# A change to a kernel

A Trainium2 kernel in raw Bass. Each change is traced through the code before it is run; then its result is given, and at the end why.

## The inputs

From the reference program:

~~~python
kernel_name = 'mk_vit_tower_d1_tok_img768_r4_92568a'
~~~

The reference program's inputs, by name, type and shape:

~~~text
x: float32 [16, 3, 64, 64]
L0_tok_W0: float32 [64, 48]
L0_tok_b0: float32 [64]
L0_tok_W1: float32 [64, 192]
L0_tok_b1: float32 [64]
L0_tok_W2: float32 [64, 768]
L0_tok_b2: float32 [64]
L0_tok_Wf: float32 [192, 192]
L0_tok_bf: float32 [192]
L0_tok_idx0: int32 [4096]
L0_tok_idx1: int32 [1024]
L0_tok_idx2: int32 [256]
L0_attn_w_inp: float32 [1, 192, 576]
L0_attn_b_inp: float32 [576]
L0_attn_w_out: float32 [1, 192, 192]
L0_attn_b_out: float32 [192]
L0_attn_omega: float32 [16, 16]
L0_ffn_v_w: float32 [192]
L0_ffn_v_b: float32 []
L0_ffn_gate_w: float32 [192, 8]
L0_ffn_gate_b: float32 [8]
L0_ffn_w1: float32 [8, 192, 768]
L0_ffn_b1: float32 [8, 768]
L0_ffn_w2: float32 [8, 768, 192]
L0_ffn_b2: float32 [8, 192]
L0_ffn_out_w: float32 [2, 192]
L0_ffn_out_b: float32 [192]
L0_ffn_bk_scale: float32 [192]
~~~

## The kernel

This version passes the check below. Parts that the changes do not touch are left out, as marked.

~~~python
from contextlib import ExitStack
import numpy as np
import concourse.bass as bass
from concourse import mybir
F32, F32R, BF16 = mybir.dt.float32, mybir.dt.float32r, mybir.dt.bfloat16
U32, I32 = mybir.dt.uint32, mybir.dt.int32
ALU = mybir.AluOpType
ACT = mybir.ActivationFunctionType
AX = mybir.AxisListType.X
P = 128
B, T, D = 16, 256, 192
NT = B * T // P
TJ = T // P
KH = D // 2
EMB = 64
H, DH, NF = 12, 16, 16
HW = NF + 1
VW = DH + 1
GH = 4
NG = H // GH
HC = H // 2
NE, FF = 8, 768
GP = 5 * (NE + 1)
# ... lines 24 to 29 stand in the diff
EPS_F, EPS_LN = 1e-6, 1e-5
UNITS = B
UF = NE * FF // UNITS
UT = UF // P
V_MAX, FEAT_CLAMP = 3.0, 10.0
def upsampling(n_in):
    pos = (np.arange(T, dtype=np.float32) + np.float32(0.5)) * np.float32(n_in / T) - np.float32(0.5)
    pos = np.clip(pos, 0.0, n_in - 1).astype(np.float32)
    i0 = np.floor(pos).astype(np.int32)
    i1 = np.minimum(i0 + 1, n_in - 1)
    w = (pos - i0).astype(np.float32)
    a = np.zeros((n_in, T), np.float32)
    np.add.at(a, (i0, np.arange(T)), np.float32(1) - w)
    np.add.at(a, (i1, np.arange(T)), w)
    return a
def wait_apart(eng, sem, value):
    eng.wait_ge(sem, value)
    eng.nop(nofuse=True)
def tokens_block(nc, a, keep, c, h_dram, x2_dram, tbl_dram):
    with ExitStack() as ctx:
        sb = lambda n, s, d=F32: ctx.enter_context(nc.sbuf_tensor("t_" + n, s, d))
        sem = lambda n: ctx.enter_context(nc.semaphore(n))
        ident_r, ew1 = keep["ident_r"], keep
        ident, made = ident_r[:].bitcast(F32), sb("made", [P, P])
        lent = keep["w2s"][:].rearrange("p n u d -> p (n u d)").bitcast(F32)
        at = [0]
        def borrow(rows, *shape):
            n = int(np.prod(shape))
            at[0] += n
            names = "abcd"[:len(shape)]
            return lent[0:rows, at[0] - n:at[0]].rearrange(f"p ({' '.join(names)}) -> p {' '.join(names)}",
# ... lines 61 to 63 left out
        r0 = borrow(P, TJ, B, 64)
        t1 = borrow(96, B, 2, 64)
        hs = borrow(P, B, TJ, D)
        idx = sb("idx", [P, 42], U32)
        g0 = sb("g0", [P, TJ, 16, 48])
        g1 = sb("g1", [P, 8, B, 12])
        g2 = sb("g2", [P, 2, B, 48])
        r1 = sb("r1", [P, B, 8, 12])
        w1 = sb("w1", [96, 2, EMB])
        w2 = sb("w2", [48, 16, EMB])
        bias = sb("bias", [P, 3])
        up2 = sb("up2", [P, TJ, 16])
        top = sb("top", [P, B, EMB])
        wf02 = sb("wf02", [P, D])
        wf1 = sb("wf1", [EMB + 1, D])
        o1 = sb("o1", [EMB + 1, B * 64])
        mix = sb("mix", [P, B, D])
        early = mix[:].rearrange("p b d -> p (b d)")[0:KH]
# ... lines 82 to 88 stand in the diff
        raw_a, raw_b = raw[:, 0], raw[:, 1]
        bank = [ctx.enter_context(nc.psum_tensor(f"tk{i}", [P, 512], F32)) for i in range(8)]
        idx_in, params_in, up1_in, top_in = sem("idx_in"), sem("params_in"), sem("up1_in"), sem("top_in")
        got1, got2, got0 = sem("got1"), sem("got2"), [sem(f"got0_{t}") for t in range(TJ)]
        const_ready, zeros_ready = sem("ident_ready"), sem("zeros_ready")
        regrouped0, regrouped1, up2_spread = sem("regrouped0"), sem("regrouped1"), sem("up2_spread")
        group_done, group_out = sem("group_done"), [sem("group_out_v"), sem("group_out_a")]
        att_in, omega_zero, omega_ready = sem("att_in"), sem("omega_zero"), sem("omega_ready")
        const_made, const_shaped, const_cut, eps_ready = sem("const_made"), sem("const_shaped"), sem("const_cut"), sem("eps_ready")
        h_out = c["h_out"]
        raw_in, w1_high, w1_low = [sem(f"raw_in{n}") for n in range(RING)], sem("w1_high"), sem("w1_low")
        pad_id_ready, pads_ready, pads_out = sem("pad_id_ready"), sem("pads_ready"), sem("pads_out")
        block = ctx.enter_context(nc.Block())
        groups = [("t2", k) for k in range(8)] + [("t1", k) for k in range(4)] + \
            [("p2", 0), ("p1", 0), ("p1", 1), ("fold", 0), ("fold", 1)] + [("mix", k) for k in range(8)]
        for t in range(TJ):
            groups += [("t0", 4 * t + k) for k in range(4)] + [("h", 8 * t + k) for k in range(8)]
        number = {g: n for n, g in enumerate(groups)}
        def wait_out(eng, *which):
            for par in range(2):
                n = [number[g] for g in which if number[g] % 2 == par]
                if n:
                    eng.wait_ge(group_out[par], max(n) // 2 + 1)
        @block.sync
        def _(sp):
            sp.dma_start(idx[:], a["idx"].bitcast(U32)).then_inc(idx_in, 16)
            for dst, src in ((w2[:], a["w2"]), (w1[:], a["w1"]), (bias[:], a["tok_b"]), (up2[:], a["up2"]),
                             (wf02[0:EMB], a["wf"][0:EMB]), (wf02[EMB:P], a["wf"][2 * EMB:]),
                             (wf1[0:EMB], a["wf"][EMB:2 * EMB]), (wf1[EMB:EMB + 1], a["bf"])):
# ... lines 118 to 126 stand in the diff
                    sp.wait_ge(omega_zero, 1)
                    for h in range(HC):
                        sp.dma_start(omega[h * NF:(h + 1) * NF, h, 0:NF], a["omega_t"]).then_inc(att_in, 16)
                    sp.dma_start(wqk_t, a["wqk_t"]).then_inc(att_in, 16)
                    for dst, src in ((c["wqkv"][:, :, 2 * H * HW:], a["wv"]), (c["w_out"][:], a["w_out"]), (c["w_gate"][:], a["w_gate"])):
                        for rows in (slice(0, KH), slice(KH, KH + 1)):
                            sp.dma_start(dst[rows], src[rows]).then_inc(att_in, 16)
                if e >= RING:
                    sp.wait_ge(w1_low, 2 * (e - RING + 1))
# ... lines 136 to 141 stand in the diff
                    b = slice(4 * q, 4 * q + 4)
                    wait_out(sp, ("h", 8 * t + 2 * q), ("h", 8 * t + 2 * q + 1))
                    sp.dma_start(h_half[:, b, t], hs[:, b, t]).then_inc(h_out[1 + q if t else 0], 16)
            sp.wait_ge(pads_out, 32)
        @block.gpsimd
        def _(pool):
            nc.gpsimd.memset(made[:], 0.0).then_inc(const_ready, 1)
            pool.wait_ge(const_ready, 1)
            nc.gpsimd.affine_select(out=made[:], in_=made[:], compare_op=ALU.not_equal, fill=1.0, base=0,
# ... lines 151 to 157 stand in the diff
                                        in_offset=bass.IndirectOffsetOnAxis(ap=idx[:, col:col + 1], axis=0)
                                        ).then_inc(done, 16)
            for j in range(2):
                gather(g2[:, j].rearrange("p b q -> p (b q)"), a["x2"], 40 + j, got2)
            pool.wait_ge(const_ready, 3)
            pool.wait_ge(pad_id_ready, 1)
# ... lines 164 to 176 stand in the diff
            g.memset(c["minus_half"][:], -0.5).then_inc(const_made, 1)
            g.iota(c["eight"][:], [[1, NE]], base=0, channel_multiplier=0,
                   allow_small_or_imprecise_dtypes=True).then_inc(const_made, 1)
            g.iota(c["region"][:], [[REGION, NE]], base=0, channel_multiplier=0,
                   allow_small_or_imprecise_dtypes=True).then_inc(const_made, 1)
            g.iota(keep["entry"][:, :, :, 0].bitcast(I32), [[0, 2], [P, TJ]], base=-T, channel_multiplier=1).then_inc(const_made, 1)
            pool.wait_ge(const_made, 9)
            causal, before, ones, block_mask, own_head = shaped
            half = HC * NF // 2
            g.affine_select(out=causal[:], in_=causal[:], compare_op=ALU.is_ge, fill=0.0, base=0,
                            pattern=[[1, P]], channel_multiplier=-1).then_inc(const_shaped, 1)
            g.affine_select(out=before[:], in_=before[:], compare_op=ALU.is_gt, fill=0.0, base=0,
                            pattern=[[1, P]], channel_multiplier=-1).then_inc(const_shaped, 1)
            g.affine_select(out=block_mask[:], in_=block_mask[:], compare_op=ALU.is_ge, fill=0.0, base=0,
                            pattern=[[-NF, HC], [0, VW]], channel_multiplier=1).then_inc(const_shaped, 1)
            g.affine_select(out=own_head[:, 0:1], in_=own_head[:, 0:1], compare_op=ALU.is_gt, fill=0.0, base=half,
                            pattern=[[0, 1]], channel_multiplier=-1).then_inc(const_shaped, 1)
            g.affine_select(out=own_head[:, 1:2], in_=own_head[:, 1:2], compare_op=ALU.is_ge, fill=0.0, base=-half,
                            pattern=[[0, 1]], channel_multiplier=1).then_inc(const_shaped, 1)
            pool.wait_ge(const_shaped, 5)
            g.affine_select(out=block_mask[:], in_=block_mask[:], compare_op=ALU.is_gt, fill=0.0, base=NF,
                            pattern=[[NF, HC], [0, VW]], channel_multiplier=-1).then_inc(const_cut, 1)
            pool.wait_ge(const_cut, 1)
            for tile in keep["sums"]:
                g.memset(tile[:], 0.0).then_inc(const_cut, 1)
            g.iota(keep["tile_no"][:], [[1, NTILE]], base=0, channel_multiplier=0,
# ... lines 203 to 205 left out
        def _(pe):
            pe.wait_ge(const_ready, 3)
            for n, (what, k) in enumerate(groups):
# ... lines 209 to 232 left out
                elif what == "fold":
                    rows = KH + k
                    pe.wait_ge(att_in, 16 * (HC + 7))
                    pe.wait_ge(omega_ready, 1)
                    for m in range(4):
                        last = pe.matmul(ps[0:rows, m * HC * HW:(m + 1) * HC * HW], wqk_t[:, m, k * KH:k * KH + rows],
                                         omega.rearrange("d h f -> d (h f)"), start=True, stop=True)
                elif what == "mix":
                    if k == 0:
                        wait_out(pe, ("p2", 0), ("p1", 0), ("p1", 1))
                        pe.wait_ge(top_in, 16)
                        pe.wait_ge(zeros_ready, 2)
# ... lines 245 to 265 left out
        def copy_out(eng, par, copy, add_bias, scale, weights):
            for n, (what, k) in enumerate(groups):
# ... lines 268 to 275 left out
                if what == "t0" and k % 4 == (par - number[("t0", k - k % 4)]) % 2:
                    t, half = k // 4, slice(8 * par, 8 * par + 8)
                    if t == 0:
                        eng.wait_ge(params_in, 16 * 8)
                        copy(r0[:, par, :, 48:], up2[:, par].unsqueeze(1).broadcast_to([P, B, 16])).then_inc(up2_spread, 1)
# ... lines 281 to 288 left out
                elif what == "p2":
                    eng.wait_ge(params_in, 16 * 8)
                    eng.wait_ge(zeros_ready, 1)
                    ins = add_bias(top[EMB:P, :, 48:], ps[EMB:P, 0:B * 16].rearrange("e (b t) -> e b t", b=B), bias[EMB:P, 2:3])
                elif what == "p1":
                    eng.wait_ge(params_in, 16 * 8)
                    ins = add_bias(o1[0:EMB, k * 512:(k + 1) * 512], ps[0:EMB, :], bias[0:EMB, 1:2])
                elif what == "fold":
                    ins = scale(c["wqkv"][0:KH + k, k, 0:2 * H * HW], ps[0:KH + k, 0:2 * H * HW], float(DH) ** -0.25)
                elif what == "mix":
                    ins = copy(mix[:, 2 * k:2 * k + 2].rearrange("p b d -> p (b d)"), ps[:, 0:2 * D])
                elif what == "t0":
                    t, n4 = k // 4, k % 4
                    ins = copy(fine[0:EMB, 4 * n4:4 * n4 + 4, t * P:(t + 1) * P], ps[0:EMB, :].rearrange("q (b p) -> q b p", b=4))
                else:
                    t, n2 = k // 8, k % 8
                    if k < 2:
                        eng.wait_ge(w1_low, 2 * NE)
                    ins = copy(hs[:, 2 * n2:2 * n2 + 2, t], ps[:, 0:2 * D].rearrange("p (b d) -> p b d", b=2))
                ins.then_inc(group_out[par], 1)
        @block.vector
        def _(dve):
# ... lines 311 to 317 stand in the diff
                dve.wait_ge(w1_high, 2 * e + 1)
                dve.tensor_tensor(w1l[:, e], raw_a[:, e % RING], w1h[:, e].bitcast(F32), ALU.subtract).then_inc(w1_low, 1)
                dve.wait_ge(w1_high, 2 * e + 2)
                dve.tensor_tensor(w1s[EMB:P, e], raw_b[EMB:P, e % RING], w1s[EMB:P, e].bitcast(F32), ALU.subtract
                                  ).then_inc(w1_low, 1)
            def low_and_omega(e):
                low_parts(e)
                if e == NE - 1:
                    dve.wait_ge(att_in, 16 * (HC + 7))
                    dve.tensor_reduce(omega_sum, omega[:, :, 0:NF], AX, ALU.add).then_inc(omega_zero, 1)
                    dve.wait_ge(omega_zero, 2)
                    dve.tensor_scalar(omega[:, :, NF], omega_sum, 0.5, None, ALU.mult).then_inc(omega_ready, 1)
            copy_out(dve, 0, lambda o, i: dve.tensor_copy(o, i),
                     lambda o, i, s: dve.tensor_scalar(o, i, s, None, ALU.add),
                     lambda o, i, f: dve.tensor_scalar(o, i, f, None, ALU.mult), low_and_omega)
        @block.scalar
        def _(act):
            def high_parts(e):
# ... lines 336 to 341 left out
def attention_programs(nc, a, keep, c, sem, h_dram, out, x2_dram, tbl_dram):
    ident_r, count, pot = keep["ident_r"], keep["count"], keep["pot"]
    ident = ident_r[:].bitcast(F32)
    w2s = keep["w2s"]
    out_tokens = out[0:B * T].rearrange("(b j p) d -> b p j d", j=TJ, p=P)
    x2_tokens = x2_dram[0:B * T].rearrange("(b j p) d -> b p j d", j=TJ, p=P)
    NP = H // 2
    CF = HC * NF
    CV = HC * VW
    with ExitStack() as ctx:
        sb = lambda n, s, d=F32: ctx.enter_context(nc.sbuf_tensor("a_" + n, s, d))
        raw = sb("raw", [P, UT, D])
        ps = lambda n, s: ctx.enter_context(nc.psum_tensor("a_" + n, s, F32))
        causal, before, block_mask, own_head = (c[n] for n in ("causal", "before", "block_mask", "own_head"))
        eps_col, eight, region, minus_half = (c[n] for n in ("eps_col", "eight", "region", "minus_half"))
        slot, entry, ones = keep["slot"], keep["entry"], keep["ones"]
        wqkv, w_out, w_gate, h_out = c["wqkv"], c["w_out"], c["w_gate"], c["h_out"]
        hb = sb("hb", [P, 4, TJ, D])
# ... lines 360 to 366 stand in the diff
        top = sb("top", [P, 2 * H])
        top_k = small[:, 11 * TJ:11 * TJ + 1]
        shift = sb("shift", [P, 2 * H])
        feat = [sb(f"feat{j}", [P, 2 * H, NF]) for j in range(TJ)]
        split = [sb(f"split{j}", [P, 2 * H, 3, NF], F32R) for j in range(TJ)]
        values = sb("values", [P, 2, TJ * H + 1, VW])
        qb_t = sb("qb_t", [CF, NP, TJ, 2, P], F32R)
        kf_t = sb("kf_t", [CF, NP, T], F32R)
        qf_t = sb("qf_t", [CF, 2, P])
        state = sb("state", [CF, 2, CV])
        masked_both = sb("masked", [P, 2, GH, P])
        masked = [masked_both[:, i] for i in range(2)]
# ... lines 379 to 385 stand in the diff
        gap, prob, total = (columns(n, 1) for n in (8, 9, 10))
        pick, sel = sb("pick", [P, 2, TJ, NE]), sb("sel", [P, 2, TJ, NE])
        chosen = sb("chosen", [P, TJ, NE], BF16)
        slot_e = sb("slot_e", [P, TJ, NE])
        slot_f = small[:, 12 * TJ:14 * TJ].rearrange("p (a b) -> p a b", a=2)
        FA, FB = ps("fa", [P, 1024]), ps("fb", [P, 1024])
        R = [FA[:, 0:512], FA[:, 512:1024], FB[:, 0:512], FB[:, 512:1024]]
        S = [ps(f"s{i}", [P, GH, P]) for i in range(2)]
        AB = ps("ab", [P, 512])
        M = ps("misc", [P, 512])
        names = """setup h_in xn_ready xnT_done xnT_out qk_done v_done v_out top_done shift_done
            feat_raw exp_done hi_ready lo_ready qT_done kT_done qf_done qT_out kT_out qf_out state_done state_out
            s_done s_out av_done att_ready attT_done attT_out proj_done h2_ready xn2_ready xn2T_done xn2T_out logit_done
            logit_out found gap_ready prob_ready picked chosen_ready counted slots_ready prefix_done place_step rows_ready
            scattered h2_stored x2_stored cleared tail rstd1_ready rstd2_ready norm_step att_step
            raw_in high low""".split()
        s = {n: sem("b_" + n) for n in names}
        SPARE = 4 * P - 2 * VW
# ... lines 404 to 416 left out
        def sync(sp):
            def load_h(b):
                sp.dma_start(hb[:, b % 4], h_dram[:, bass.ds(b, 1)].rearrange("p b (j d) -> p (b j) d", j=TJ)
                             ).then_inc(s["h_in"], 16)
            def emit(i, one, two, tail, choice):
# ... lines 422 to 430 left out
                if one:
                    if not (fixed(i) and i == 0):
                        wait_apart(sp, s["low"], i)
                    sp.dma_start(raw[:], a["ew2"][:, bass.ds(i, 1)].rearrange("k u f d -> k (u f) d")).then_inc(s["raw_in"], 16)
                if tail:
                    wait_apart(sp, s["h2_ready"], i - 1)
                    sp.dma_start(out_tokens[bass.ds(i - 2, 1)].rearrange("b p j d -> (b p) j d"),
                                 hb[:, (i + 2) % 4]).then_inc(s["h2_stored"], 16)
                    wait_apart(sp, s["xn2_ready"], i - 1)
                    rows = x2_tokens[bass.ds(i - 2, 1)].rearrange("b p j d -> (b p) j d")
                    sp.dma_start(rows[:, :, 0:D], xn2[:]).then_inc(s["x2_stored"], 16)
                    sp.dma_start(rows[:, :, D:XW], xn2[:, :, P:D]).then_inc(s["x2_stored"], 16)
# ... lines 443 to 448 left out
        def gpsimd(pool):
            g = nc.gpsimd
            g.memset(values[:, :, 0:TJ * H, DH:VW], 1.0).then_inc(s["setup"], 1)
# ... lines 452 to 457 left out
            def rstd(ready, b, mv, out, sem_name, count):
                wait_apart(pool, s[sem_name], count)
                g.tensor_scalar(var_eps[ready][:], mv[:, :, 1], EPS_LN, None, ALU.add).then_inc(s[ready], 1)
                pool.wait_ge(s[ready], 2 * b + 1)
                g.tensor_tensor(out[:], var_eps[ready][:], minus_half[:], ALU.pow).then_inc(s[ready], 1)
# ... lines 463 to 466 left out
                    g.tensor_tensor(split[j][:, own, c], feat[j][:, own], split[j][:, own, 0].bitcast(F32), ALU.subtract
                                    ).then_inc(s["lo_ready"], 1)
            rstd("rstd1_ready", 0, mv, rstd1, "norm_step", 4)
            def emit(i, one, two, tail, choice):
                if tail:
                    rstd("rstd2_ready", i - 2, mv2, rstd2, "tail", 5 * (i - 2) + 4)
                if one:
                    low_part(i, 0)
                    wait_apart(pool, s["high"], i + 1)
                    v = lambda c: w2s[:, bass.ds(i, 1), :, c * D:(c + 1) * D].rearrange("k u f d -> k (u f) d")
                    g.tensor_tensor(v(1), raw[:], v(0).bitcast(F32), ALU.subtract).then_inc(s["low"], 1)
                    if not (fixed(i) and i == B - 1):
                        rstd("rstd1_ready", i + 1, mv, rstd1, "norm_step", 5 * (i + 1) + 4)
                    low_part(i, 1)
                if choice:
                    if not fixed(i) or i >= 4:
                        pool.wait_ge(s["scattered"], 64 * (i - 3))
                    wait_apart(pool, s["rows_ready"], 3 * (i - 2))
# ... lines 485 to 491 stand in the diff
        def beside(o):
            first = AB[:, o:o + 2 * VW].rearrange("p (n v) -> p n v", v=VW)
            part, seg, col = first.ap
            return bass.AP(tensor=first.tensor, offset=first.offset, ap=[part, (SPARE - o, 2), seg, col])
        def tensor(pe):
            def keep_busy(n):
                for _ in range(n):
                    pe.matmul(S[0][:].rearrange("p h t -> p (h t)"), ident_r[:],
                              keep["w1h"][:].rearrange("p u f -> p (u f)")[:, 0:4 * P], start=True, stop=True)
            keep_busy(24)
            pe.wait_ge(s["setup"], 4)
            pe.wait_ge(s["cleared"], 1)
            def turn(dst, src, n=KH):
                for c in range(2):
                    for j in range(TJ):
                        last = pe.transpose(dst[0:KH, c * T + j * P:c * T + (j + 1) * P],
                                            src[:, j, c * KH:(c + 1) * KH], ident[:])
                return last
            def emit(i, one, two, tail, choice):
# ... lines 511 to 529 left out
                def average(n):
# ... lines 531 to 535 left out
                    o = j * 2 * P + g * GH * VW
                    pe.wait_ge(s["s_out"], 6 * b + n + 1)
                    for r in range(GH):
                        h = j * H + g * GH + r
                        own_and_zeros = values[:, (i + 1) % 2, h:TJ * H + 1:TJ * H - h]
                        last = pe.matmul(beside(o + r * VW), masked[n % 2][:, r],
                                         own_and_zeros.unsqueeze(1).broadcast_to([P, 2, 2, VW]),
# ... lines 543 to 570 left out
                if choice:
# ... lines 572 to 578 left out
                    for j in range(TJ):
                        pe.matmul(all_of, ones[:], count[:, j].unsqueeze(1).broadcast_to([P, TJ, NE]), start=False, stop=False)
# ... lines 581 to 622 left out
                if tail:
# ... lines 624 to 627 left out
                    for j in range(TJ):
                        for c in range(2):
                            last = pe.matmul(M[:, 2 * CV + j * GP:2 * CV + (j + 1) * GP].rearrange("p (n e) -> p n e", e=NE + 1),
                                             xn2_t[0:KH + c, c, j * P:(j + 1) * P],
                                             w_gate[0:KH + c, c].unsqueeze(1).broadcast_to([KH + c, GP // (NE + 1), NE + 1]),
# ... lines 633 to 659 left out
                if one:
                    pe.wait_ge(s["qT_out"], TJ * i + 1)
                    for c in range(2):
                        last = pe.transpose(FA[0:CF, NP * P + c * P:NP * P + (c + 1) * P],
                                            feat[1][:, c * HC:(c + 1) * HC].rearrange("p h f -> p (h f)"), ident[:])
                    last.then_inc(s["qf_done"], 1)
                    turn_queries(1)
                if one:
# ... lines 668 to 672 left out
                    for c in range(2):
                        last = pe.matmul(M[0:CF, c * CV:(c + 1) * CV], feat[0][:, H + c * HC:H + (c + 1) * HC].rearrange("p h f -> p (h f)"),
                                         values[:, i % 2, c * HC:(c + 1) * HC].rearrange("p h v -> p (h v)"),
# ... lines 676 to 678 left out
        def scalar(act):
            def emit(i, one, two, tail, choice):
                b = i - 1
                def features(j):
# ... lines 683 to 685 left out
                    act.activation(feat[j][:], feat[j][:], ACT.Identity, bias=eps_col[:, 0:1]).then_inc(s["exp_done"], 1)
# ... lines 687 to 690 left out
                    for n, at in ((0, slice(0, 3, 2)), (1, slice(0, 2))):
                        own = slice(n * H, (n + 1) * H)
                        act.copy(split[j][:, own, at], feat[j][:, own].unsqueeze(2).broadcast_to([P, H, 2, NF])
# ... lines 694 to 700 left out
                def queries_out(j):
# ... lines 702 to 704 left out
                    for r in range(2):
                        last = act.activation(qb_t[:, :, j, r], FA[0:CF, 0:NP * P].rearrange("p (n t) -> p n t", n=NP),
                                              ACT.Copy, scale=own_head[:, r:r + 1])
# ... lines 708 to 711 left out
                if one:
# ... lines 713 to 715 left out
                    act.copy(w2s[:, bass.ds(i, 1), :, 0:D].rearrange("k u f d -> k (u f) d"), raw[:]).then_inc(s["high"], 1)
# ... lines 717 to 738 left out
        def vector(dve):
            v = nc.vector
            v.memset(count[:], 0.0).then_inc(s["cleared"], 1)
            def norm_stats(src, stats, mv, sem_name, b):
                for j in range(TJ):
                    v.bn_stats(stats[:, j], src[:, j]).then_inc(s[sem_name], 1)
                wait_apart(dve, s[sem_name], 5 * b + 2)
                for j in range(TJ):
                    v.bn_aggr(mv[:, j], stats[:, j]).then_inc(s[sem_name], 1)
            def norm_apply(src, mv, rstd, dst, sem_name, done, rstd_ready, b):
                dve.wait_ge(s[rstd_ready], 2 * (b + 1))
                for j in range(TJ):
                    v.tensor_scalar(dst[:, j], src[:, j], mv[:, j, 0:1], rstd[:, j:j + 1], ALU.subtract, ALU.mult
                                    ).then_inc(s[done if j else sem_name], 1)
            def bc(ap, n):
                return ap.unsqueeze(2).broadcast_to([P, ap.shape[1], n])
            def stats1(b):
                wait_apart(dve, s["h_in"], 16 * (b + 1))
                norm_stats(hb[:, b % 4], stats, mv, "norm_step", b)
            def apply1(b):
# ... lines 759 to 761 left out
                norm_apply(hb[:, b % 4], mv, rstd1, xn, "norm_step", "xn_ready", "rstd1_ready", b)
            def feature_scores(i, j):
# ... lines 764 to 766 left out
                v.tensor_reduce(top[:], sc[:, :, 0:NF], AX, ALU.max).then_inc(s["top_done"], 1)
                dve.wait_ge(s["top_done"], n + 1)
                v.tensor_reduce(top_k[:], top[:, H:], AX, ALU.max).then_inc(s["top_done"], 1)
                v.tensor_tensor(shift[:, 0:H], sc[:, 0:H, NF], top[:, 0:H], ALU.add).then_inc(s["top_done"], 1)
                dve.wait_ge(s["top_done"], n + 3)
                v.tensor_scalar(shift[:, H:], sc[:, H:, NF], top_k[:, 0:1], None, ALU.add).then_inc(s["top_done"], 1)
# ... lines 773 to 776 left out
                v.tensor_tensor(feat[j][:], sc[:, :, 0:NF], bc(shift[:], NF), ALU.subtract).then_inc(s["shift_done"], 1)
            def mask(i, n):
# ... lines 779 to 781 left out
                v.tensor_tensor(masked[n % 2], S[n % 2][:], causal[:].unsqueeze(1).broadcast_to([P, GH, P]), ALU.mult
# ... lines 783 to 818 left out
            def take_state(b):
# ... lines 820 to 822 left out
                v.tensor_tensor(state[:], M[0:CF, 0:2 * CV].rearrange("p (c x) -> p c x", c=2),
                                block_mask[:].rearrange("p h v -> p (h v)").unsqueeze(1).broadcast_to([CF, 2, CV]),
                                ALU.mult).then_inc(s["state_out"], 1)
            def normalise(b):
                ab = AB[:].rearrange("p (j x) -> p j x", j=TJ)[:, :, 0:H * VW].rearrange("p j (h v) -> p j h v", v=VW)
# ... lines 828 to 830 left out
                v.tensor_scalar(by_j, ab[:, :, :, DH], EPS_F * NF, None, ALU.add).then_inc(s["att_step"], 1)
# ... lines 832 to 838 left out
                v.tensor_tensor(att[:].rearrange("p j (h d) -> p j h d", d=DH), ab[:, :, :, 0:DH],
                                by_j.unsqueeze(3).broadcast_to([P, TJ, H, DH]), ALU.mult
                                ).then_inc(s["att_ready"], 1)
            def project(b):
# ... lines 843 to 847 left out
                norm_stats(h2, stats2, mv2, "tail", b)
            def norm2(b):
# ... lines 850 to 852 left out
                norm_apply(h2, mv2, rstd2, xn2, "tail", "xn2_ready", "rstd2_ready", b)
            def top_two(b):
# ... lines 855 to 862 left out
                v.tensor_scalar(pot[:, bass.ds(b, 1)].rearrange("p b j -> p (b j)"), lg[:, :, NE], -V_MAX, V_MAX,
                                ALU.max, ALU.min).then_inc(s["logit_out"], 1)
            def choose(b):
                dve.wait_ge(s["found"], 4 * b + 4)
                v.tensor_tensor(pick[:], eight[:].unsqueeze(1).unsqueeze(1).broadcast_to([P, 2, TJ, NE]),
                                where[:, :, 0:2].rearrange("p j k -> p k j").unsqueeze(3).broadcast_to([P, 2, TJ, NE]),
# ... lines 869 to 871 left out
            def place(b):
                n = 4 * b
                dve.wait_ge(s["prefix_done"], b + 1)
                v.tensor_tensor(slot_e[:], M[:, 0:TJ * NE].rearrange("p (j e) -> p j e", j=TJ),
                                region[:].unsqueeze(1).broadcast_to([P, TJ, NE]), ALU.add).then_inc(s["slots_ready"], 1)
# ... lines 877 to 880 left out
                v.tensor_tensor(sel[:], pick[:], slot_e[:].unsqueeze(1).broadcast_to([P, 2, TJ, NE]), ALU.mult
# ... lines 882 to 885 left out
                v.reciprocal(entry[:, 0, :, 1], total[:]).then_inc(s["place_step"], 1)
                dve.wait_ge(s["place_step"], n + 2)
                v.tensor_reduce(slot_f[:], sel[:], AX, ALU.add).then_inc(s["place_step"], 1)
                v.tensor_scalar(entry[:, :, :, 0].bitcast(I32), entry[:, :, :, 0].bitcast(I32), float(T), None, ALU.add
# ... lines 890 to 892 left out
                v.tensor_tensor(entry[:, 1, :, 1], prob[:], entry[:, 0, :, 1], ALU.mult).then_inc(s["rows_ready"], 1)
# ... lines 894 to 905 left out
def experts_programs(nc, a, keep, ctx, sem, attention, x2_dram, tbl_dram, out, v_dram, g_dram, spec_dram):
    ident_r, count, pot = keep["ident_r"], keep["count"], keep["pot"]
# ... lines 908 to 914 left out
    sb = lambda n, s, d=F32: ctx.enter_context(nc.sbuf_tensor("e_" + n, s, d))
    ps = lambda n, s: ctx.enter_context(nc.psum_tensor("e_" + n, s, F32))
    w1h, w1l, w1s = (keep[n][:].rearrange("p (e u) f -> p e (u f)", e=NE) for n in ("w1h", "w1l", "w1s"))
    w2s = keep["w2s"][:].rearrange("p (e u) f d -> p e (u f) d", e=NE)
# ... lines 919 to 924 left out
    tiles_i, tiles_f = sb("tiles_i", [1, NE], I32), sb("tiles_f", [1, NE])
    jump = sb("jump", [1, NE])
    sums = keep["sums"] + [sb("sums3", [1, PAD + NE])]
    tile_no = keep["tile_no"]
    ex_f, row_f = sb("ex_f", [1, NTILE]), sb("row_f", [1, NTILE])
    ex_i, row_i = sb("ex_i", [1, NTILE], I32), sb("row_i", [1, NTILE], I32)
    warm = sb("warm", [1, 1])
    tag = sb("tag", [P, 16, 2, 2])
    x = sb("x", [P, 2, 2, XW])
    xh, xl = sb("xh", [P, 2, TW], F32R), sb("xl", [P, TW], F32R)
    xl1 = sb("xl1", [P, TW], F32R)
    hid = sb("hid", [P, FT, TW])
    hh, hl = sb("hh", [P, FT, TW], F32R), sb("hl", [P, FT, TW], F32R)
    y = sb("y", [P, 2, D])
    ones = keep["ones"][:]
    lanes, forth, home = slice(EMB, EMB + LANES), slice(EMB, EMB + B), slice(EMB + 32, EMB + LANES)
    shared = sb("shared", [P, 1136])
    at = [0]
    def cut(tile, n):
        at[0] += n
        return tile[lanes, at[0] - n:at[0]]
# ... lines 946 to 968 left out
    XT = ps("xt", [P, 2, TW])
    HID = ps("hidden", [P, 4, 2, TW])
    Y = ps("yp", [P, 2, 512])
    SPEC = ps("spec_p", [P, 512])
    past = XT[0:1].rearrange("p a b -> p (a b)")[:, 0:NTILE * NE].rearrange("p (n e) -> p n e", e=NE)
# ... lines 974 to 976 left out
        added""".split()
    s = {n: sem("f_" + n) for n in names}
    tag_in = [sem(f"f_tag_in{n}") for n in range(16)]
    x_in, g_in, spec_out = ([sem(f"f_{n}{k}") for k in range(2)] for n in ("x_in", "g_in", "spec_out"))
    apart = [shared[:, 0:2 * D], shared[:, 2 * D:4 * D], wide[:, 0:2 * D], space[:, 4 * D:6 * D]]
    y_bufs = [y[:]] + [t.rearrange("p (j d) -> p j d", j=2) for t in apart]
    NY = len(y_bufs)
    def y_of(i):
        return y_bufs[(i - HOLD + 1) % NY] if i >= HOLD else y_bufs[0]
    pair = lambda i: i - SPEC0
    out_rows, spec_rows = ([t[n * B * T // 2:(n + 1) * B * T // 2].rearrange("(p k) d -> p (k d)", p=P) for n in range(2)]
                           for t in (out, spec_dram))
    def sync(sp):
        attention["left"](sp)
        sp.dma_start(b1[:], a["eb1_t"]).then_inc(s["bias_in"], 16)
        def load_tag(i):
            at = sp.value_load(row_i[0:1, i:i + 1], min_val=0, max_val=NE * REGION)
            if i == 0:
# ... lines 995 to 1001 stand in the diff
        sp.wait_ge(s["consts"], 3)
        for r in (0, 32):
            sp.dma_start(raw_b2[r:r + NE], a["eb2"]).then_inc(s["bias_in"], 16)
        sp.dma_start(scale, a["bk_scale"].broadcast_to([P, D])).then_inc(s["spec_w_in"], 16)
        for r in range(3):
            sp.dma_start(w_spec[32 * r:32 * r + 1], a["out_wb"][r:r + 1]).then_inc(s["spec_w_in"], 16)
        for i in range(2, 4):
            load_tag(i)
        sp.wait_ge(s["pot_ready"], 1)
        sp.dma_start(v_dram, pot_t).then_inc(s["v_out"], 16)
        sp.wait_ge(s["v_out"], 16)
        for r in (forth, home):
            sp.dma_start(v[r], v_dram.rearrange("(b j) p -> b (j p)", j=TJ)).then_inc(s["v_in"], 16)
        for i in range(4, SPEC0 + 11):
            load_tag(i)
        def load_g(b):
            if b >= 2:
# ... lines 1019 to 1031 left out
        for b in range(B):
# ... lines 1033 to 1035 left out
            if b % 2 and SPEC0 + 11 + b // 2 < NTILE:
                load_tag(SPEC0 + 11 + b // 2)
    def gpsimd(pool):
# ... lines 1039 to 1045 left out
        def gather(i):
# ... lines 1047 to 1049 left out
            for j in range(2):
                pool.indirect_dma_start(out=x[:, i % 2, j], out_offset=None, in_=x2_dram,
                                        in_offset=bass.IndirectOffsetOnAxis(ap=tag[:, i % 16, j, 0:1].bitcast(U32), axis=0)
# ... lines 1053 to 1055 left out
        for i in range(NTILE):
            ahead = 4 if i <= HOLD else 5 if i <= LAST_HOLD else 6
            if i + ahead < NTILE:
# ... lines 1059 to 1072 left out
            for j in range(2):
                pool.indirect_dma_start(out=out, in_=y_of(i)[:, j], in_offset=None,
                                        out_offset=bass.IndirectOffsetOnAxis(ap=tag[:, i % 16, j, 0:1].bitcast(U32), axis=0),
                                        compute_op=ALU.add).then_inc(s["y_out"], 16)
        pool.wait_ge(s["y_out"], 32 * NTILE)
    def tensor(pe):
# ... lines 1079 to 1109 left out
        def second(i):
            e = pe.value_load(ex_i[0:1, bass.ds(i, 1)], min_val=0, max_val=NE - 1)
            if not (isinstance(i, int) and i == 0):
                pe.wait_ge(s["y_ready"], 2 * i)
            w = lambda f, n: w2s[:, bass.ds(e, 1), f, 0:n].rearrange("p e d -> p (e d)")
# ... lines 1115 to 1151 left out
        for i in range(2 * (SPEC0 // 2), NTILE):
            first(i, i % 2)
            if i + 1 < NTILE:
# ... lines 1155 to 1160 left out
        second(NTILE - 1)
    def scalar(act):
# ... lines 1163 to 1175 left out
        def emit(i, front, back_):
            if front:
                e = act.value_load(ex_i[0:1, bass.ds(i, 1)], min_val=0, max_val=NE - 1)
                if not (isinstance(i, int) and i == 0):
                    act.wait_ge(s["hid_low"], 3 * i)
                for f in range(FT):
# ... lines 1182 to 1184 left out
                    act.activation(hid[:, f], HID[:, f % 4, f // 4], ACT.Gelu_apprx_tanh,
                                   bias=b1[:, bass.ds(e, 1), f]).then_inc(s["hid_ready"], 1)
                if not (isinstance(i, int) and i in (0, NTILE - 1)):
# ... lines 1188 to 1201 left out
        for i in range(NTILE + 1):
            emit(i, i < NTILE, i > 0)
    def vector(dve):
# ... lines 1205 to 1213 left out
        then(g.tensor_scalar(tiles_f[:], n_of[:], float(TW - 1), None, ALU.add))
        then(g.tensor_copy(tiles_i[:], tiles_f[:]))
        then(g.tensor_scalar(tiles_i[:], tiles_i[:], 8, None, ALU.logical_shift_right))
        then(g.tensor_copy(sums[0][:, PAD:], tiles_i[:]))
        then(g.tensor_scalar(jump[:], sums[0][:, PAD:], float(-TW), float(REGION), ALU.mult, ALU.add))
        for n in range(3):
            then(g.tensor_tensor(sums[n + 1][:, PAD:], sums[n][:, PAD:], sums[n][:, PAD - (1 << n):PAD - (1 << n) + NE],
                                 ALU.add))
        start = sums[3][:, PAD:]
        per_tile = lambda ap: ap.unsqueeze(1).broadcast_to([1, NTILE, NE])
        then(g.tensor_tensor(past[:], tile_no[:].unsqueeze(2).broadcast_to([1, NTILE, NE]), per_tile(start), ALU.is_ge))
# ... lines 1225 to 1228 left out
        then(g.scalar_tensor_tensor(out=row_f[:], in0=tile_no[:], scalar=float(TW), in1=row_f[:], op0=ALU.mult, op1=ALU.add))
# ... lines 1230 to 1238 left out
        def stage(i):
# ... lines 1240 to 1242 left out
            for n, w in enumerate((w1h, w1l, w1s)):
                g.tensor_copy(w1[:, i % 2, n], w[:, bass.ds(e, 1)].rearrange("p e f -> p (e f)").bitcast(F32)).then_inc(s["staged"], 1)
# ... lines 1245 to 1261 left out
        def chain_step(k):
            chain(g.tensor_tensor(part[:, 0], sol[:, k + 1], sol[:, k], ALU.add))
            chain(g.tensor_tensor(part[:, 1], sol[:, k + 1, :, :, ::-1],
                                  turn_x[:, k].unsqueeze(2).broadcast_to([LANES, SEG, 2, 2]), ALU.mult))
# ... lines 1266 to 1272 left out
        def chain_carries(r):
            per_seg = size.unsqueeze(2).broadcast_to([LANES, SEG, 2])
# ... lines 1275 to 1279 left out
        def chain_carry(n):
            tmp = part[:, 0, 0:4].rearrange("p a b c -> p a (b c)")
            chain(g.tensor_tensor(tmp, carry[:, n].rearrange("p r c u d -> p (r c) (u d)"),
                                  vec[:, n].rearrange("p u c -> p (u c)").unsqueeze(1).broadcast_to([LANES, 4, 4]), ALU.mult))
# ... lines 1284 to 1290 left out
        def chain_terms():
            chain(g.tensor_tensor(terms, sol[:, 1:].rearrange("p k s u c -> p k s (u c)"),
                                  coef.rearrange("p s u c -> p s (u c)").unsqueeze(1).broadcast_to([LANES, SL + 1, SEG, 4]),
# ... lines 1294 to 1296 left out
        now, before = run[:, 1:], run[:, 0:SL]
# ... lines 1298 to 1311 left out
        def chain_ratio():
            chain(g.tensor_tensor(ratio[:, 1], prod[:, 1], prod[:, 0], ALU.subtract))
            chain(g.tensor_tensor(ratio, ratio, inverse.unsqueeze(1).broadcast_to([LANES, 2, SL, SEG]), ALU.mult))
# ... lines 1315 to 1382 left out
        for i in range(NTILE + 1):
            if i == 0:
                low_x(1)
            if i < NTILE:
                for f in range(0, FT, 2):
                    dve.wait_ge(s["hid_high"], 3 * i + f // 2 + 1)
                    g.tensor_tensor(hl[:, f:f + 2].rearrange("p f t -> p (f t)"), hid[:, f:f + 2].rearrange("p f t -> p (f t)"),
                                    hh[:, f:f + 2].rearrange("p f t -> p (f t)").bitcast(F32), ALU.subtract).then_inc(s["hid_low"], 1)
                    if f == 0 and 0 < i and i + 1 < NTILE:
                        low_x(i + 1)
                    if f == 0 and 0 <= pair(i) < B // 2:
                        take_spec(2 * pair(i))
            if i > 0:
                for j in range(2):
                    dve.wait_ge(s["low_ready"], 2 * (i - 1) + j + 1)
                    g.scalar_tensor_tensor(out=y_of(i - 1)[:, j], in0=Y[:, j, 0:D], scalar=tag[:, (i - 1) % 16, j, 1:2],
                                           in1=y_of(i - 1)[:, j], op0=ALU.mult, op1=ALU.add).then_inc(s["y_ready"], 1)
            if i < NTILE:
                g.tensor_copy(pick[:], row_of[:, bass.ds(expert[i], 1)].broadcast_to([P, P])).then_inc(s["picked"], 1)
            if 0 <= pair(i) < B // 2:
                take_spec(2 * pair(i) + 1)
            if i + 2 < NTILE:
                stage(i + 2)
            chain_part(i)
    return dict(sync=sync, gpsimd=gpsimd, tensor=tensor, scalar=scalar, vector=vector)
# ... lines 1408 to 1414 stand in the diff
        ident_r = ctx.enter_context(nc.sbuf_tensor("ident", [P, P], F32R))
        count = ctx.enter_context(nc.sbuf_tensor("count", [P, TJ, NE], BF16))
        pot = sb("pot", [P, B, TJ])
        w1 = {n: ctx.enter_context(nc.sbuf_tensor("x_" + n, [P, UNITS, UF], F32R)) for n in ("w1h", "w1l", "w1s")}
# ... lines 1419 to 1425 stand in the diff
        sem = lambda n: ctx.enter_context(nc.semaphore(n))
# ... lines 1427 to 1436 stand in the diff
            attention = attention_programs(nc, a, keep, c, sem, h_dram, out, x2_dram, tbl_dram)
        experts = experts_programs(nc, a, keep, ctx, sem, attention, x2_dram, tbl_dram, out, v_dram, g_dram, spec_dram)
        block = ctx.enter_context(nc.Block())
        @block.sync
        def _(sp):
            attention["sync"](sp)
            experts["sync"](sp)
        @block.gpsimd
        def _(pool):
            attention["gpsimd"](pool)
            experts["gpsimd"](pool)
        @block.tensor
        def _(pe):
            attention["tensor"](pe)
            experts["tensor"](pe)
        @block.scalar
        def _(act):
            attention["scalar"](act)
# ... lines 1455 to 1459 left out
def layouts(i):
# ... lines 1461 to 1479 left out
    def halves(w, b):
        n = w.shape[1]
        return np.concatenate([w.reshape(2, KH, n).transpose(1, 0, 2), np.broadcast_to(b, (1, 2, n))], 0)
# ... lines 1483 to 1493 left out
def kernel(**inputs):
# ... lines 1495 to 1500 left out
    out = nc.dram_tensor("result", (B * T + TW, D), F32, kind="ExternalOutput").ap()
# ... lines 1502 to 1504 left out
~~~

## The check

Each version is built for the chip and then run in the instruction-level simulator with its race detector on. The run must end, and the outputs must be finite and agree with the reference within bounds. A version can fail by a data race, a semaphore race, a deadlock, NaN or inf, wrong values, a read of memory that it has not written, or a refusal by the build. The simulator fills memory that was never written with NaN and refuses most reads of bytes that still belong to an earlier tile.

## Change 1, to the kernel above

~~~diff
--- before.py
+++ after.py
@@ -24,6 +24,8 @@
 TW = 2 * P
 REGION = B * T + TW
 NSLOT = NE * REGION + TW
+ROW, PADS = 16, 8
+BLOCKS = -(-NSLOT // (PADS * 128))
 XW = D + EMB
 PAD = NE // 2
 NTILE = (2 * B * T + NE * (TW - 1)) // TW
@@ -82,7 +84,7 @@
         wqk_t = early[:, 0:4 * (D + 1)].rearrange("p (n d) -> p n d", n=4)
         omega = early[:, 4 * (D + 1):4 * (D + 1) + HC * HW].rearrange("p (h f) -> p h f", h=HC)
         omega_sum = early[:, 4 * (D + 1) + HC * HW:4 * (D + 1) + HC * HW + HC]
-        pad_id, pads, no_row = sb("pad_id", [P, NSLOT // P], I32), sb("pads", [P, NSLOT // P, 2]), sb("no_row", [P, XW])
+        pad_id, pads, no_row = sb("pad_id", [P, PADS], I32), sb("pads", [P, PADS, ROW]), sb("no_row", [P, XW])
         w1h, w1l, w1s = (ew1[n][:].rearrange("p (e u) f -> p e (u f)", e=NE) for n in ("w1h", "w1l", "w1s"))
         RING = 4
         raw = hs.rearrange("p b j d -> p (b j d)").rearrange("p (n r f) -> p n r f", n=2, r=RING)
@@ -118,9 +120,6 @@
                 sp.dma_start(dst, src).then_inc(params_in, 16)
             sp.dma_start(top[0:EMB], a["w0_b0"].unsqueeze(1).broadcast_to([EMB, B, EMB])).then_inc(top_in, 16)
             sp.dma_start(fine[EMB:P], a["up1"].unsqueeze(1).broadcast_to([EMB, B, T])).then_inc(up1_in, 16)
-            sp.wait_ge(pads_ready, 3)
-            sp.dma_start(tbl_dram.rearrange("(p n) c -> p (n c)", p=P), pads[:].rearrange("p n c -> p (n c)")).then_inc(pads_out, 16)
-            sp.dma_start(x2_dram[B * T:].rearrange("(j p) c -> p j c", j=2), no_row[:].unsqueeze(1).broadcast_to([P, 2, XW])).then_inc(pads_out, 16)
             of_expert = lambda rows, e: a["ew1"][rows, 2 * e:2 * e + 2].rearrange("k u f -> k (u f)")
             for e in range(NE):
                 if e == RING:
@@ -136,6 +135,10 @@
                 sp.dma_start(raw_a[:, e % RING], of_expert(slice(0, P), e)).then_inc(raw_in[e % RING], 16)
                 for r in (0, EMB):
                     sp.dma_start(raw_b[r:r + EMB, e % RING], of_expert(slice(P, D), e)).then_inc(raw_in[e % RING], 16)
+            sp.wait_ge(pads_ready, 3)
+            sp.dma_start(tbl_dram.rearrange("(m p r) c -> p m (r c)", p=P, r=PADS),
+                         pads[:].rearrange("p r c -> p (r c)").unsqueeze(1).broadcast_to([P, BLOCKS, PADS * ROW])).then_inc(pads_out, 16)
+            sp.dma_start(x2_dram[B * T:].rearrange("(j p) c -> p j c", j=2), no_row[:].unsqueeze(1).broadcast_to([P, 2, XW])).then_inc(pads_out, 16)
             h_half = h_dram.rearrange("p b (j d) -> p b j d", j=TJ)
             for t in range(TJ):
                 for q in range(B // 4):
@@ -151,7 +154,7 @@
                                     pattern=[[-1, P]], channel_multiplier=1).then_inc(const_ready, 1)
             pool.wait_ge(const_ready, 2)
             nc.gpsimd.tensor_copy(ident_r[:], made[:]).then_inc(const_ready, 1)
-            nc.gpsimd.iota(pad_id[:], [[1, NSLOT // P]], base=0, channel_multiplier=NSLOT // P).then_inc(pad_id_ready, 1)
+            nc.gpsimd.iota(pad_id[:], [[1, PADS]], base=0, channel_multiplier=PADS).then_inc(pad_id_ready, 1)
             pool.wait_ge(idx_in, 16)
             def gather(out, src, col, done):
                 pool.indirect_dma_start(out=out, out_offset=None, in_=src,
@@ -164,13 +167,15 @@
             nc.gpsimd.memset(top[EMB:P], 0.0).then_inc(zeros_ready, 1)
             pool.wait_ge(zeros_ready, 1)
             nc.gpsimd.memset(o1[EMB:EMB + 1], 1.0).then_inc(zeros_ready, 1)
+            pool.wait_ge(zeros_ready, 2)
+            nc.gpsimd.memset(keep["entry_rows"][:], 0.0).then_inc(zeros_ready, 1)
             for j in range(8):
                 gather(g1[:, j].rearrange("p b q -> p (b q)"), a["x1"], 32 + j, got1)
             for t in range(TJ):
                 for j in range(16):
                     gather(g0[:, t, j], a["x0"], t * 16 + j, got0[t])
             g = nc.gpsimd
-            pool.wait_ge(zeros_ready, 2)
+            pool.wait_ge(zeros_ready, 3)
             shaped = [c["causal"], c["before"], keep["ones"], c["block_mask"], c["own_head"]]
             for tile in shaped:
                 g.memset(tile[:], 1.0).then_inc(const_made, 1)
@@ -311,7 +316,7 @@
             dve.memset(omega, 0.0).then_inc(omega_zero, 1)
             dve.wait_ge(pad_id_ready, 1)
             dve.tensor_scalar(pads[:, :, 0].bitcast(I32), pad_id[:], TW - 1, B * T, ALU.bitwise_and, ALU.bitwise_or).then_inc(pads_ready, 1)
-            dve.memset(pads[:, :, 1], 0.0).then_inc(pads_ready, 1)
+            dve.memset(pads[:, :, 1:ROW], 0.0).then_inc(pads_ready, 1)
             dve.memset(no_row[:], 0.0).then_inc(pads_ready, 1)
             dve.memset(c["eps_col"][:], EPS_F).then_inc(eps_ready, 1)
             def low_parts(e):
@@ -360,7 +365,9 @@
         small = sb("small", [P, 14 * TJ])
         columns = lambda n, k: small[:, n * TJ:(n + k) * TJ]
         pairs = lambda n: columns(n, 2).rearrange("p (a b) -> p a b", a=2)
-        stats, mv, rstd1 = sb("stats", [P, TJ, 6]), pairs(0), columns(2, 1)
+        stats_both = sb("stats", [P, 2, TJ, 6])
+        stats, stats2 = stats_both[:, 0], stats_both[:, 1]
+        mv, rstd1 = pairs(0), columns(2, 1)
         var_eps = {n: columns(3 + m, 1) for m, n in enumerate(("rstd1_ready", "rstd2_ready"))}
         xn = sb("xn", [P, TJ, D])
         xn_t = sb("xn_t", [KH + 1, 2, T])
@@ -379,7 +386,7 @@
         den = sb("den", [P, TJ * H])
         att = sb("att", [P, TJ, D])
         att_t = sb("att_t", [KH + 1, 2, T])
-        stats2, mv2, rstd2 = sb("stats2", [P, TJ, 6]), pairs(5), columns(7, 1)
+        mv2, rstd2 = pairs(5), columns(7, 1)
         xn2 = att
         xn2_t = att_t
         best, where = sb("best", [P, TJ, NE]), sb("where", [P, TJ, NE], U32)
@@ -485,7 +492,7 @@
                     for j in range(TJ):
                         for k in range(2):
                             pool.indirect_dma_start(
-                                out=tbl_dram, in_=entry[:, k, j], in_offset=None,
+                                out=tbl_dram, in_=keep["entry_rows"][:, 2 * (k * TJ + j):2 * (k * TJ + j) + ROW], in_offset=None,
                                 out_offset=bass.IndirectOffsetOnAxis(ap=slot[:, k, j:j + 1], axis=0)
                             ).then_inc(s["scattered"], 16)
             sched(pool, emit)
@@ -995,7 +1002,7 @@
                 sp.wait_ge(attention["scattered"], 16 * 4 * B)
             if i >= 16:
                 sp.wait_ge(s["y_out"], 32 * (i - 15))
-            sp.dma_start(tag[:, i % 16], tbl_dram[bass.ds(at, TW)].rearrange("(j p) c -> p j c", j=2)).then_inc(tag_in[i % 16], 16)
+            sp.dma_start(tag[:, i % 16], tbl_dram[bass.ds(at, TW), 0:2].rearrange("(j p) c -> p j c", j=2)).then_inc(tag_in[i % 16], 16)
         sp.wait_ge(s["table_ready"], 2)
         for i in range(2):
             load_tag(i)
@@ -1408,7 +1415,7 @@
 def vit_layer(nc, a, out):
     scratch = lambda n, shape: nc.dram_tensor(n, shape, F32).ap()
     h_dram = scratch("h_dram", (P, B, TJ * D))
-    x2_dram, tbl_dram = scratch("x2_dram", (B * T + TW, XW)), scratch("tbl_dram", (NSLOT, 2))
+    x2_dram, tbl_dram = scratch("x2_dram", (B * T + TW, XW)), scratch("tbl_dram", (BLOCKS * PADS * P, ROW))
     v_dram, g_dram, spec_dram = scratch("v_dram", (NT, P)), scratch("g_dram", (2, B, T)), scratch("spec_dram", (B * T, D))
     with ExitStack() as ctx:
         sb = lambda n, s: ctx.enter_context(nc.sbuf_tensor(n, s, F32))
@@ -1419,7 +1426,8 @@
         w2s = ctx.enter_context(nc.sbuf_tensor("x_w2s", [P, UNITS, UT, 2 * D], F32R))
         keep = dict(ident_r=ident_r, count=count, pot=pot, w2s=w2s, **w1)
         keep["slot"] = ctx.enter_context(nc.sbuf_tensor("slot", [P, 2, TJ], U32))
-        keep["entry"], first_row = sb("entry", [P, 2, TJ, 2]), sb("first_row", [1, NTILE + 3 * (PAD + NE)])
+        keep["entry_rows"], first_row = sb("entry", [P, 2 * TJ * 2 + ROW]), sb("first_row", [1, NTILE + 3 * (PAD + NE)])
+        keep["entry"] = keep["entry_rows"][:, 0:2 * TJ * 2].rearrange("p (k j c) -> p k j c", k=2, j=TJ)
         keep["tile_no"] = first_row[:, 0:NTILE]
         keep["ones"] = ctx.enter_context(nc.sbuf_tensor("ones", [P, P], BF16))
         keep["sums"] = [first_row[:, NTILE + n * (PAD + NE):NTILE + (n + 1) * (PAD + NE)] for n in range(3)]
@@ -1427,10 +1435,11 @@
         h_out = [sem(f"h_out{n}") for n in range(1 + B // 4)]
         with ExitStack() as inner:
             sb = lambda n, s, d=F32: inner.enter_context(nc.sbuf_tensor("c_" + n, s, d))
+            few = sb("few", [P, 2 * NE + TJ + 3])
             c = dict(causal=sb("causal", [P, P], BF16), before=sb("before", [P, P], BF16),
-                     block_mask=sb("block_mask", [HC * NF, HC, VW], BF16), own_head=sb("own_head", [HC * NF, 2]),
-                     eps_col=sb("eps_col", [P, 1]), eight=sb("eight", [P, NE]), region=sb("region", [P, NE]),
-                     minus_half=sb("minus_half", [P, TJ]),
+                     block_mask=sb("block_mask", [HC * NF, HC, VW], BF16), own_head=few[0:HC * NF, 2 * NE + TJ + 1:],
+                     eps_col=few[:, 2 * NE + TJ:2 * NE + TJ + 1], eight=few[:, 0:NE], region=few[:, NE:2 * NE],
+                     minus_half=few[:, 2 * NE:2 * NE + TJ],
                      wqkv=sb("wqkv", [KH + 1, 2, 2 * H * HW + D]), w_out=sb("w_out", [KH + 1, 2, D]),
                      w_gate=sb("w_gate", [KH + 1, 2, NE + 1]), h_out=h_out)
             tokens_block(nc, a, keep, c, h_dram, x2_dram, tbl_dram)
~~~

### Trace

1. The diff in order.
   - Constants ROW=16, PADS=8, BLOCKS.
   - `pad_id` and `pads` shrink to [128,8] and [128,8,16].
   - The two pad DMAs move behind the `ew1` load loop and the table fill becomes a broadcast.
   - The `pad_id` iota changes shape.
   - A Pool memset of `entry_rows` brings `zeros_ready` to 3, and the later wait asks 3.
   - The memset of `pads` covers columns 1 to 15.
   - `stats` and `stats2` share a tile.
   - The scatter source is a 16-wide window.
   - `load_tag` reads columns 0:2.
   - `tbl_dram` becomes (BLOCKS·PADS·P, 16).
   - `entry` becomes a view of `entry_rows` [128,24].
   - Five small constants are cut from `few` [128,21].

2. Table size. TW=256, REGION=4096+256=4352, NSLOT=8·4352+256=35072. 35072/1024=34.25, so BLOCKS=35 and the table has 35840 rows. The destination `"(m p r) c -> p m (r c)"` with p=128, r=8 gives [128,35,128]. The source is `pads` as [128,128], broadcast to [128,35,128]. The shapes agree. The zero step is on the source and in a later dimension; the Trainium skill's DMA page lets a source repeat, and the destination names each element once.

3. Does a repeated block give the right ids? Row m·1024+8p+r gets `(8p+r) & 255 | 4096`. Since 1024 is a multiple of 256, this equals the row number's low eight bits or 4096, as before. At m=0, p=0, r=0 it is 4096; at m=17, p=31, r=7 it is 255|4096=4351; the last row 35839 gives 4351. Every value lies below the 4352 rows of `x2_dram`. The iota `[[1, PADS]]` with channel multiplier 8 produces 8p+r, and `dve.wait_ge(pad_id_ready, 1)` stands before its use.

4. Are all bytes of `pads` written before the DMA? Column 0 by tensor_scalar, columns 1:16 by memset, `no_row` by memset: three increments, and `sp.wait_ge(pads_ready, 3)` precedes both DMAs. The two writes into `pads` touch disjoint words.

5. Could the move on SP deadlock? The load loop waits on `omega_zero` and `w1_low`. DVE reaches `low_parts` after the pad writes, which need only the early Pool iota. Nothing printed outside SP waits on `pads_out`. SP issues both DMAs before its `h` stores, and still ends with `sp.wait_ge(pads_out, 32)`, so the block does not end before the fill lands. The attention block's scatters therefore follow the fill.

6. `zeros_ready`: memset of `top` gives 1, a wait for 1, memset of `o1` gives 2, a wait for 2, memset of `entry_rows` gives 3. PE's `wait_ge(zeros_ready, 2)` can be met only by the first two, since the third is issued after value 2 is seen. The wait for 1 in `p2` is likewise unambiguous. The iota into `keep["entry"][:, :, :, 0]` comes after `pool.wait_ge(zeros_ready, 3)`, so the zero cannot land over the iota. The nine `const_made` increments are unchanged: five shaped, `minus_half`, `eight`, `region`, `entry`.

7. The scatter window. `entry` columns 0:8 are laid out k, j, c with strides 4, 2, 1. The start 2·(2k+j) is 0, 2, 4, 6, matching (k,j). The last window is 6:22, inside 24. Columns 8:24 were zeroed, and the block boundary orders that before attention. The first two words go to table columns 0 and 1, the row size 16 matches `tbl_dram`, and slots keep unit rows.

8. Does a wider read race with the DVE writes? A window for (0,0) now reads all entries. For b=0 at i=3 Pool waits `rows_ready` 3·1=3, for b=7 at i=10 it waits 24, and for b=15 it waits 48. The last such increment is on `entry[:, 1, :, 1]`, which also needs the reciprocal. So all eight columns are final for that b. The next b's writes must stay behind the old scatters. The DVE wait is in the left-out lines of `place`. The four scatters share `scattered`, whose increments complete in no fixed order, so a sound wait before the first overwrite must cover all 64. The first printed overwrite, `v.reciprocal(entry[:, 0, :, 1]`, already conflicts with the old narrow scatters and thus rests on that wait; the later writes follow it on DVE. The printed lines show no finer wait, and nothing new escapes it.

9. Table reads. `tbl_dram[bass.ds(at, TW), 0:2]` with at at most 34816 ends at 35072, inside 35840. Rearranged it is [128,2,2], equal to `tag[:, i % 16]`. Its wait `attention["scattered"], 16 * 4 * B` = 1024 = 64·16 covers every scatter. Columns 2:16 of a scattered row hold neighbouring entries but are never read.

10. `stats_both` is [128,2,2,6]; `stats[:, j]` and `stats2[:, j]` remain [128,6], at disjoint bytes. `mv`, `mv2` keep columns 0:2 and 5:7 of `small` units.

11. `few` has width 16+2+3=21: `eight` 0:8, `region` 8:16, `minus_half` 16:18, `eps_col` 18, `own_head` 19:21 on 96 partitions. No overlap, all start at partition 0, all fp32. Pool writes its columns and DVE writes column 18, disjoint words. The uses `[:]`, `[:, r:r + 1]` and `unsqueeze` suit a slice as they suit `keep["tile_no"]`.

12. Space and aliasing. `entry` grows by 64 bytes for the whole kernel. `few` and the joined `stats` save only padding, and the tokens block frees 1064+1680 bytes in `pad_id` and `pads`. The expert total cannot be formed from the printed lines. Expert tiles reuse the memory of the `c_` and `a_` tiles, and `few` now comes first there. The handoff waits are mostly left out; SP starts its expert part with `attention["left"](sp)`. No printed line reveals an expert write ahead of a reader of `few`.

13. Weighing. No certain fault appears. The riskiest new access is the 16-wide scatter source, which overlaps entries other than its own; it is closed by the zeroing under `zeros_ready` 3 and by `wait_apart(pool, s["rows_ready"], 3 * (i - 2))`. Residual risk is 64 bytes of space and the shifted aliasing. The forecast is that the version passes.

Verdict before the run: it passes the check (chance of passing: 82 in 100).

### Result

The version passed the check.

## Why change 1 passed

A near version failed with a data race:

~~~text
RaceCondition: Serialization hazard (Pool instruction with Q7 core 0 writing SBUF partitions 64-79 then Pool instruction with Q7 core 4 writing SBUF partitions 64-79): the earlier instruction is Pool instruction #13 and engine Pool is only synchronized with Pool instructions through #12 when the current instruction issues; two Q7 cores both reading, or both writing, the same 16 SBUF partitions at the same time can corrupt data and hang the Pool engine (seen on trn2 hardware). Make the Pool engine wait for the earlier instruction's completion before it issues the current one.
Earlier instruction:
[cut]
~~~

From that version to this one:

~~~diff
--- before.py
+++ after.py
@@ -168,4 +168,5 @@
             pool.wait_ge(zeros_ready, 1)
             nc.gpsimd.memset(o1[EMB:EMB + 1], 1.0).then_inc(zeros_ready, 1)
+            pool.wait_ge(zeros_ready, 2)
             nc.gpsimd.memset(keep["entry_rows"][:], 0.0).then_inc(zeros_ready, 1)
             for j in range(8):
~~~

The easiest place to break is the new Pool memset. `nc.gpsimd.memset(o1[EMB:EMB + 1], 1.0)` starts at partition 64, so Q7 core 0 serves the block 64-79. `memset(keep["entry_rows"][:], 0.0)` starts at partition 0, so core 4 serves that block. The tiles differ, but two cores write the same 16 partitions. The Trainium skill's GPSIMD page says consecutive Pool instructions are no barrier between cores.

The line that keeps it right is `pool.wait_ge(zeros_ready, 2)`, placed between the two memsets: value 2 needs the `o1` memset to be complete. The near version lacks only this line. Its message has core 0, then core 4, writing 64-79, with instruction #13 unsynchronized and Pool synchronized through #12. The part shown names no operands. The repair settles the pair as `o1` against `entry_rows`: the `top` memset is already covered by `pool.wait_ge(zeros_ready, 1)`, so the added wait newly orders only the `o1` memset before the `entry_rows` memset.

The deciding rule, that two cores must not both write the same 16 partitions at once, comes from the message, which says that this can corrupt data and hang the Pool engine, as seen on trn2 hardware. The later `pool.wait_ge(zeros_ready, 3)` separates the new memset from the memsets of `shaped`.

The trace in hindsight. The forecast was right. Step 6 quoted the deciding wait for 2, but used it only to show that semaphore values are unambiguous. It never asked which Q7 cores the start partitions 64 and 0 put on 64-79, and step 13 named the scatter window as the riskiest access instead, so the forecast came out right without weighing this hazard. Step 8 rested on left-out waits in `place`, and step 12 on left-out handoffs and an unformed space total. The pass settles that the space fits and, in the simulator, that the wider scatter reads and the shifted aliasing raise no race; no chip run is shown.

To carry over. When a Pool memset is added next to another Pool write, compare the start partitions of both operands even if the tiles differ, and check that a completion wait stands between them where different Q7 cores would serve the same 16 partitions.
